# A change to a kernel

A Trainium2 kernel in raw Bass. Each change is traced through the code before it is run; then its result is given, and at the end why.

## The inputs

The reference program's inputs, by name, type and shape:

~~~text
L0_attn_hidden_states: float32 [4, 512, 256]
L0_attn_Wq: float32 [256, 256]
L0_attn_bq: float32 [256]
L0_attn_Wk: float32 [256, 64]
L0_attn_bk: float32 [64]
L0_attn_Wv: float32 [256, 64]
L0_attn_bv: float32 [64]
L0_attn_Wo: float32 [256, 256]
L0_attn_bo: float32 [256]
L0_ffn_ln_w: float32 [256]
L0_ffn_ff_ln_w: float32 [256]
L0_ffn_wq: float32 [256, 2048]
L0_ffn_wk: float32 [256, 512]
L0_ffn_wv: float32 [256, 512]
L0_ffn_wo: float32 [2048, 256]
L0_ffn_wg: float32 [256, 16]
L0_ffn_w1: float32 [16, 256, 256]
L0_ffn_w3: float32 [16, 256, 256]
L0_ffn_w2: float32 [16, 256, 256]
L1_attn_q_kernel: float32 [256, 2048]
L1_attn_k_kernel: float32 [256, 512]
L1_attn_v_kernel: float32 [256, 512]
L1_attn_out_kernel: float32 [2048, 256]
L1_ffn_in_gamma: float32 [256]
L1_ffn_in_beta: float32 [256]
L1_ffn_agg_w: float32 [256, 256]
L1_ffn_agg_b: float32 [256]
L1_ffn_pn_gamma: float32 [256]
L1_ffn_pn_beta: float32 [256]
L1_ffn_d1_w: float32 [256, 1024]
L1_ffn_d1_b: float32 [1024]
L1_ffn_d2_w: float32 [1024, 256]
L1_ffn_d2_b: float32 [256]
L1_ffn_bc_w: float32 [256, 256]
L1_ffn_bc_b: float32 [256]
L1_ffn_gate_w: float32 [256, 256]
L1_ffn_gate_b: float32 [256]
L1_ffn_out_gamma: float32 [256]
L1_ffn_out_beta: float32 [256]
~~~

## The kernel

This version passes the check below. Parts that the changes do not touch are left out, as marked.

~~~python
import itertools
import numpy as np
import concourse.bass as bass
from concourse import mybir
from contextlib import ExitStack
P = 128
B, S, D = 4, 512, 256
T = S // P
NT = B * T
KC = D // P
E, TOPK, H = 16, 4, 256
HC = H // P
KV = 4
# ... lines 14 to 18 left out
QW = 512
KW = 128
# ... lines 21 to 43 left out
        self.sem, self.n = sem, 0
    def up(self, by=1):
        self.n += by
        return (self, self.n)
# ... lines 48 to 52 left out
    def wait_ge(self, *values):
        flat, most = list(values), {}
        while flat:
            v = flat.pop()
            if isinstance(v, list):
                flat.extend(v)
            elif v is not None and v[1] > max(self.met.get(v[0], 0), most.get(v[0], 0)):
                most[v[0]] = v[1]
        for count, value in most.items():
            self.eng.wait_ge(count.sem, value)
            self.met[count] = value
class Own:
    def __init__(self, made):
        self.made, self.n = made, 0
    def turn(self):
        self.n += 1
        return (self.made, self.n - 1)
# ... lines 70 to 73 left out
        self.before, self.full, self.free = (bank.empty, bank.uses - 1), (bank.filled, bank.uses), (bank.empty, bank.uses)
# ... lines 75 to 80 left out
    def take(self):
        self.n += 1
        return Use(self.banks[(self.n - 1) % len(self.banks)])
class Slot:
    def __init__(self, ap, after):
        self.ap, self.after, self.users = ap, after, []
class Ring:
    def __init__(self, aps):
        self.slots, self.n = [Slot(a, []) for a in aps], 0
    def take(self):
        i = self.n % len(self.slots)
        self.slots[i] = Slot(self.slots[i].ap, self.slots[i].users)
        self.n += 1
        return self.slots[i]
class Step:
    def __init__(self, kind, of=None):
        self.kind, self.of = kind, of
# ... lines 98 to 103 left out
def cols(c0, n):
    return slice(c0, c0 + n)
class Plan:
    def __init__(self, nc, io, out, ctx):
        self.nc, self.io, self.out, self.ctx = nc, io, out, ctx
        self.order = []
        self.scalar_made, self.vector_made, self.pool_made = (self.count(n) for n in ("scalar_made", "vector_made", "pool_made"))
        banks = [ctx.enter_context(nc.psum_tensor(f"bank{i}", [P, BANK], F32)) for i in range(8)]
# ... lines 112 to 114 left out
        self.ident = top("ident", [P, P])
# ... lines 116 to 123 left out
        self.earlier, self.every = top("earlier", [P, P], BF16), top("every", [P, P], BF16)
# ... lines 125 to 136 left out
        def sb(name, shape, dt=F32):
            return stack.enter_context(self.nc.sbuf_tensor(f"{prefix}_{name}", shape, dt, side=side))
        return sb
    def step(self, kind, of=None):
        s = Step(kind, of)
        self.order.append(s)
        return s
# ... lines 144 to 146 left out
        s.made = [self.pool_made.up() for _ in range(2)]
# ... lines 148 to 160 left out
        s.after = [(b.empty, b.uses) for b in self.banks]
# ... lines 162 to 169 left out
        s.count, s.after = self.stage_loaded[i], slot.after
        slot.loaded = s.count.up(16 * len(pieces))
        return slot
    def split(self, slot, width, hi, lo, after=None, view=lambda a: a):
        s = self.step("split")
        s.raw, s.hi, s.lo, s.loaded, s.after = view(slot.ap[:, 0:width]), hi, lo, slot.loaded, after
        s.hi_made, s.lo_made = self.scalar_made.up(), self.pool_made.up()
        slot.users.append(s.lo_made)
        return s.lo_made
    def norm_buffers(self, sb, name, parts=P, tiles=T):
# ... lines 180 to 187 left out
        s.norm, s.tiles, s.eps, s.ready, s.after = norm, tiles, eps, ready, norm.read
# ... lines 189 to 193 left out
    def feature_major(self, srcs, ready, ring, hi, lo, scale=None, scale_ready=None, after=None):
        made, turned = [], []
# ... lines 196 to 206 left out
    def attention(self, ph, wide, roomy, ahead):
        nc, io = self.nc, self.io
        stack = ExitStack()
        sb = self.allocator(stack, f"p{ph}", ("left", "right")[ph % 2])
        A = Phase()
        A.wide = wide
        A.hd = hd = 128 if wide else 64
        A.nk = nk = KW // hd
# ... lines 215 to 217 left out
        A.scale = 1.0 / float(np.sqrt(hd))
# ... lines 219 to 232 left out
        A.n_all = sb("n_tiles", [P, 4 * D])
# ... lines 234 to 236 left out
        A.w_hi, A.w_lo = (sb(f"w_{s}", [P, 2, KC * WQKV], F32R) for s in ("hi", "lo"))
        A.o_hi, A.o_lo = (sb(f"o_{s}", [P, 2, KV * D], F32R) for s in ("hi", "lo"))
        A.cs, A.sn = sb("cos", [P, T, hd]), sb("sin", [P, T, hd])
        A.lnw = sb("lnw", [P, KC])
        A.mask = sb("mask", [P, 2 * P if wide else S], BF16)
# ... lines 242 to 244 left out
        s.after, s.count = fence, self.count(f"p{ph}_const")
        s.cos, s.sin = (io["rope1_cos"], io["rope1_sin"]) if wide else (io["rope0_cos"], io["rope0_sin"])
        s.norm_w = None if wide else io["L0_ffn_ln_w"]
        A.const = s.count.up(32 if wide else 48)
        s.zeroed, A.masked = self.pool_made.up(), self.pool_made.up()
        if wide:
            A.masked = self.pool_made.up()
        w_ready, o_ready, w_used, o_used = {}, {}, {}, {}
# ... lines 253 to 260 left out
            self.fence()
        A.aT_hi, A.aT_lo = (sb(f"aT_{s}", [P, B, KC, S], F32R) for s in ("hi", "lo"))
        rope_a = Ring([sb(f"rope_a{i}", [P, QW + KW])[:, :] for i in range(2)])
        rope_b = Ring([sb(f"rope_b{i}", [P, QW + KW])[:, :] for i in range(1)])
        tm = Ring([sb(f"tm{i}", [P, QW + nk * P])[:, :] for i in range(2)])
        v_sb = Ring([sb(f"v{i}", [P, T, KW])[:, :, :] for i in range(3)])
        q_st = Ring([sb(f"q{i}", [P, 8, P], F32R)[:, :, :] for i in range(5)])
# ... lines 268 to 274 stand in the diff
        n_tile = Ring([A.n_all[:, i * D:(i + 1) * D] for i in range(4)])
        if wide:
            sring, tring, wring = (Banks(self.banks[i:j]) for i, j in ((0, 2), (2, 4), (4, 8)))
        else:
            sring, tring = Banks(self.banks[0:4]), Banks(self.banks[4:8])
            wring = tring
        aT_ready, r2_read = {}, [None]
# ... lines 282 to 309 left out
        def prepare(c, b, unit):
# ... lines 311 to 315 left out
            rotated = {}
# ... lines 317 to 321 left out
        def products_of(c, b, unit, t, rotated):
            s = self.step("q_product", A)
            s.c, s.b, s.t, s.use, s.ready = c, b, t, wring.take(), [aT_ready[b], w_ready[c]]
            qb = s.use
            yield
            s = self.step("q_rotate", A)
            s.c, s.b, s.t, s.qb, s.kb, s.ready = c, b, t, qb, wring.take(), [aT_ready[b], w_ready[c]]
# ... lines 329 to 350 stand in the diff
            s.use, s.q = wring.take(), q_st.take()
            s.hi_made = self.scalar_made.up()
            yield
            k = self.step("k_turn", A)
            k.t, k.tm, k.q, k.q_use, k.q_hi = t, s.tm, s.q, s.use, s.hi_made
            k.use, k.k, k.hi_made = wring.take(), unit.k, self.scalar_made.up()
            s.tm.users.append(k.use.full)
            yield
            lo = self.step("k_low", A)
# ... lines 360 to 385 left out
        def exponentials():
            for sc in waiting:
                s = self.step("exp", A)
                s.o, s.j, s.use, s.prob, s.max_made = sc.o, sc.j, sc.use, sc.prob, sc.max_made
                sc.o.exps.append(sc.use.free)
            waiting.clear()
        def normalise(o):
            s = self.step("normalise", A)
            s.o, s.exps = o, o.exps
            s.inverted = self.vector_made.up()
# ... lines 396 to 401 stand in the diff
            if kt == o.nkt - 1:
                for pr in o.probs:
                    pr.users.append(s.use.full)
            o.prT.append(s.prT)
# ... lines 406 to 428 stand in the diff
            s.i = o.b * T + o.t
            s.res_ready = self.res_ready[s.i]
            self.res_ready[s.i] = s.use.free
            if not wide and o.c == NU - 1:
                done.append(s.i)
                if o.t % 2 or o.b == B - 1 and o.t == 2:
                    routing.append(self.route(self.routed, list(done), wring, 0 if (o.b, o.t) == (B - 1, T - 1) else 3))
                    done.clear()
# ... lines 437 to 445 left out
        made = Phase()
# ... lines 447 to 449 left out
        prev = settled = full = None
        pend = []
        for n_u, (c, b) in enumerate(units):
            unit = made
# ... lines 454 to 473 left out
            if not wide and (c, b) == (NU - 1, 0):
                self.routed = self.router(ph, A.rows, A.n_all, [x.users for x in n_tile.slots] + [self.sorted_clear], self.sorted_clear)
            for t, g in steps:
                if (t, g) == steps[-1] and c == 0 and b + 2 < B:
                    next(normed[b + 2])
                cur = group(c, b, unit, t, g)
                nturn = prev.nkt if prev else 0
# ... lines 481 to 491 stand in the diff
                    project_out(settled)
                    settled = None
                beside()
                if not wide:
                    scores(cur, 2, 3)
                for kt in range(0, min(2, nturn)):
                    turn(prev, kt)
# ... lines 499 to 504 stand in the diff
                    weighed = None
                for kt in range(2, nturn):
                    turn(prev, kt)
                exponentials()
                if wide:
                    scores(cur, 3)
                    exponentials()
                beside()
                settled = weighed
                pend = pend + [prev] if prev else []
                full = None
                if prev and prev.g == nk - 1:
                    full, pend = pend, []
                if g == nk - 1:
                    unit.q[t].users.append(cur.scored)
                prev = cur
            unit.k.users.append(cur.scored)
            for _ in back:
# ... lines 523 to 534 stand in the diff
        s = self.step("blank", A)
        s.zeroed, A.blanked = self.pool_made.up(), self.vector_made.up()
        s.after = self.tables_made
        A.blank_count = self.count(f"p{ph}_blanked")
    def clear(self, A, e):
        s = self.step("clear", A)
        s.e, s.after = e, self.sorted_read
# ... lines 542 to 561 left out
        s.count, s.after, s.tables = self.count(f"p{ph}_lnw"), w_free, self.tables_made
# ... lines 563 to 569 left out
        R.free = w_free
# ... lines 571 to 579 left out
        s.tiles, s.ready, s.after = tiles, [self.res_ready[i] for i in tiles], R.read.norm
# ... lines 581 to 593 left out
        s.n, s.padded, s.after = n, padded, R.read.norm
# ... lines 595 to 601 left out
        s.slots, s.ready, s.use = slots, made, ring.take()
        turn = s.use
        yield
        s = self.step("route_turned", R)
        s.n, s.use, s.hT = n, turn, R.hT.take()
# ... lines 607 to 609 left out
        s.n, s.hT, s.ready, s.use = n, hT, turn.free, ring.take()
# ... lines 611 to 614 left out
        s.n, s.use, s.after = n, logits, R.read.small
# ... lines 616 to 622 left out
        s.n, s.ready, s.use = n, picked, ring.take()
# ... lines 624 to 626 left out
        s.n, s.use, s.counted, s.slots, s.exped, s.place = n, ranks, R.counted, slots, exped, R.place.take()
# ... lines 628 to 630 left out
        s.inverted, s.placed = self.vector_made.up(), self.vector_made.up()
        s.gated = [self.vector_made.up() for _ in tiles]
        R.counted, R.read.small = s.use.free, [s.placed, s.use.free]
        ready = [s.placed, s.gated]
        yield
        s = self.step("route_send", R)
        s.slots, s.place, s.ready, s.clear = slots, place, ready, R.clear
# ... lines 638 to 649 left out
        sb = self.allocator(stack, f"p{ph}", ("left", "right")[ph % 2])
        yield
        A = Phase()
        R = self.routed
        fence = self.fence()
        A.w = sb("w", [P, E, EW])
        A.jump = sb("jump", [P, TOPK * TOPK - 1])
        A.upto = sb("upto", [P, E, E])
        A.day = sb("day", [P, 2])
        A.start = sb("start", [P, 2, E])
        A.iota = sb("iota", [P, 2 + 2 * E + TOPK * TOPK - 1], I32)
# ... lines 661 to 666 left out
        A.gate = sb("gate", [P, LATER])
        A.pick = sb("pick", [P, E])
        A.over = sb("over", [P, E, TOPK * TOPK - 1])
        A.cnt, A.ov, A.end, A.beg, A.lo, A.inn, A.w1 = (sb(n, [P, E]) for n in ("cnt", "ov", "end", "beg", "lo", "inn", "w1"))
        A.cum = sb("cum", [P, E, E])
        A.three, A.sums, A.list = sb("three", [P, 3, E]), sb("sums", [P, 3]), sb("list", [P, 2])
        A.li = sb("li", [1, 2 * P], I32)
        A.which = sb("which", [P, LATER + 1, E], BF16)
        A.one = sb("one", [P, LATER + 1, E])
        A.xin = sb("xin", [P, NT, D])
        upring, turnring, yring = Banks(self.banks[0:2]), Banks(self.banks[2:6]), Banks(self.banks[6:8])
        A.w_count = [self.count(f"p{ph}_w{e}") for e in range(E)]
# ... lines 679 to 681 left out
        s.after = fence
        s.upto = [self.pool_made.up() for _ in range(2)]
        s.iotas = [self.pool_made.up() for _ in range(5)]
        A.tables = [self.vector_made.up() for _ in range(3)]
# ... lines 686 to 737 left out
        A.add_count, A.added = [self.count(f"p{ph}_add{i}") for i in range(2)], [list(R.all_saved), list(self.saved)]
# ... lines 739 to 781 left out
    def small_attention(self, ph, ahead):
        io = self.io
        stack = ExitStack()
        sb = self.allocator(stack, f"p{ph}", ("left", "right")[ph % 2])
        A = Phase()
# ... lines 787 to 789 left out
        A.w_hi, A.w_lo = (sb(f"w_{s}", [P, KC, WW], F32R) for s in ("hi", "lo"))
        A.b_raw, A.sign, A.fill = sb("b_raw", [2, QK]), sb("sign", [2, 1]), sb("fill", [2, S])
        A.b_hi, A.b_st, A.ones = sb("b_hi", [2, QK], F32R), sb("b_st", [2, QK], F32R), sb("ones", [2, S], F32R)
        A.bv, A.bo = sb("bv", [P, KD]), sb("bo", [P, D])
# ... lines 794 to 800 left out
        s.after, s.count = self.boundary, self.count(f"p{ph}_const")
# ... lines 802 to 812 left out
        s.parts = [(lambda a, f=to: f(a[:, :]), lambda a, f=x: f(a[:, :])) for to, x in (by_group(0, D), by_group(D, KD))]
# ... lines 814 to 819 left out
        A.q_st = [sb(f"q_st{i}", [P, SKV, S], F32R) for i in range(2)]
        A.k_st = [sb(f"k_st{i}", [P, SKV, S], F32R) for i in range(2)]
        v_aug = Ring([sb(f"v_aug{i}", [P, T, SKV, VR])[:, :, :, :] for i in range(2)])
        s = self.step("small_ones", A)
        s.after, s.ones, s.count = fence, ones, self.count(f"p{ph}_ones")
# ... lines 825 to 833 left out
        prT = Ring([sb(f"prT{i}", [P, S])[:, :] for i in range(12)])
# ... lines 835 to 837 left out
        oT_hi, oT_lo = (Ring([sb(f"oT_{s}{i}", [P, KC, S], F32R)[:, :, :] for i in range(1)]) for s in ("hi", "lo"))
        norms = [self.norm_buffers(sb, f"ln{b}") for b in range(B)]
        n_tile = Ring([sb(f"n_tile{i}", [P, D])[:, :] for i in range(4)])
        sring, tring = Banks(self.banks[0:3]), Banks(self.banks[3:6])
        oring, wring, first_ring = Banks(self.banks[6:7]), Banks(self.banks[7:8]), Banks(self.banks[3:6] + self.banks[7:8])
# ... lines 843 to 954 left out
        def attend(b, qt):
# ... lines 956 to 958 left out
            def value(kv, kt, exps, ob, half):
# ... lines 960 to 966 left out
                weighed = s.use.full if kt == T - 1 else self.values_weighed.up()
# ... lines 968 to 982 left out
            for g in range(2):
                kv = qt * 2 + g
                ob = []
                for kt in range(T):
                    exps = []
# ... lines 988 to 999 left out
        def tail(b):
            oh, ol = oT_hi.take(), oT_lo.take()
            otm = o_tm_of[b]
            o_ready, turned = [], None
# ... lines 1004 to 1052 left out
    def thought(self, ph, final, roomy, ahead):
# ... lines 1054 to 1090 left out
        wring, cring = Banks(self.banks[0:6]), Banks(self.banks[6:8])
# ... lines 1092 to 1106 left out
        def gates(b):
            layer_norm(norm, [b * T + t for t in range(T - 1)])
            yield
            hi, lo = uT_hi.take(), uT_lo.take()
# ... lines 1111 to 1246 left out
def tensor_program(pe, plan):
    w = Gate(pe)
    ident = plan.ident
    experts_at = {e: e * EW for e in range(E)}
    w.wait_ge(plan.constants_made)
    for s in plan.order:
# ... lines 1253 to 1255 left out
        elif s.kind == "feature":
            w.wait_ge(s.use.before)
# ... lines 1258 to 1261 left out
        elif s.kind in ("q_product", "q_rotate"):
# ... lines 1263 to 1266 left out
            w.wait_ge(use.before, *s.ready)
            for k in range(KC):
                hi, lo = A.aT_hi[:, s.b, k, tok], A.aT_lo[:, s.b, k, tok]
# ... lines 1270 to 1273 left out
        elif s.kind == "q_turn":
            w.wait_ge(s.use.before, s.ready)
# ... lines 1276 to 1278 left out
        elif s.kind == "k_turn":
            w.wait_ge(s.use.before)
# ... lines 1281 to 1283 left out
        elif s.kind == "scores":
# ... lines 1285 to 1288 left out
            w.wait_ge(*(h.use.before for h in s.heads), *s.ready)
# ... lines 1290 to 1295 left out
                        ins.then_inc(h.use.full[0].sem)
        elif s.kind == "turn":
            o = s.o
            w.wait_ge(s.use.before)
            for j in range(KV):
                w.wait_ge(o.norms[j])
                ins = pe.transpose(s.use.ap[:, j * P:(j + 1) * P], o.probs[j].ap[:, s.kt * P:(s.kt + 1) * P], ident[:, :])
# ... lines 1303 to 1308 stand in the diff
                    w.wait_ge(o.prT_made[kt], o.u.v_made[o.t])
                    ins = pe.matmul(s.use.ap[cols(o.g * A.hd, A.hd), :], o.u.v.ap[:, o.k0 + kt, cols(o.g * A.hd, A.hd)],
                                    o.prT[kt].ap, start=kt == 0, stop=kt == first.nkt - 1)
            ins.then_inc(s.use.full[0].sem)
        elif s.kind == "project_out":
            c = s.o.c
            ohi = A.o_hi[:, c % 2, :].rearrange("p (j n) -> p j n", j=KV)
            olo = A.o_lo[:, c % 2, :].rearrange("p (j n) -> p j n", j=KV)
            out = s.use.ap[:, 0:D]
            w.wait_ge(s.use.before, *s.ready)
            for j in range(KV):
                hi, lo = s.hi.ap[:, cols(j * P, P)], s.lo.ap[:, cols(j * P, P)]
# ... lines 1321 to 1324 left out
        elif s.kind == "small_product":
            part, out = cols(s.c0, s.width), s.use.ap[0:s.width, :]
            w.wait_ge(s.use.before, *s.ready)
# ... lines 1328 to 1334 left out
        elif s.kind == "small_values":
            tok, part, out = cols(s.t * P, P), cols(D + KD, KD), s.use.ap[:, s.t * KD:(s.t + 1) * KD]
            w.wait_ge(s.use.before)
# ... lines 1338 to 1343 left out
        elif s.kind == "maximum":
            w.wait_ge(s.use.before, *s.ready)
# ... lines 1346 to 1348 left out
        elif s.kind == "store_maxima":
            w.wait_ge(s.use.before, s.lo, s.hi)
# ... lines 1351 to 1353 left out
        elif s.kind == "attend":
            rows = cols(s.r * RT, ROWS + 2)
            w.wait_ge(s.use.before, s.ready)
            pe.matmul(s.use.ap, A.k_st[s.b % 2][rows, s.kv, cols(s.kt * P, P)], A.q_st[s.b % 2][rows, s.kv, :],
                      start=True, stop=True).then_inc(s.use.full[0].sem)
        elif s.kind == "value":
            w.wait_ge(s.use.before, A.zeroed, *s.v_ready)
# ... lines 1361 to 1441 left out
        elif s.kind == "list_spread":
            w.wait_ge(s.turned.before, s.counted[-1])
# ... lines 1444 to 1446 left out
            for i, use in enumerate(s.uses):
                w.wait_ge(use.before, s.whiched)
# ... lines 1449 to 1451 left out
        elif s.kind == "block_turn":
            o = s.o
            w.wait_ge(o.turned.before, o.loaded)
# ... lines 1455 to 1457 left out
        elif s.kind == "block_up":
            o, k = s.o, s.half
            at = experts_at[o.i]
            w.wait_ge(o.up.before, o.turned.free, s.w_ready)
# ... lines 1462 to 1469 left out
        elif s.kind == "block_aturn":
            o = s.o
            w.wait_ge(o.at.before, o.up.free)
# ... lines 1473 to 1475 left out
        elif s.kind == "block_down":
            o = s.o
            at = experts_at[o.i]
            w.wait_ge(o.down.before, o.at.free)
# ... lines 1480 to 1483 left out
def scalar_program(act, plan):
    w = Gate(act)
    made = plan.scalar_made.sem
    for s in plan.order:
# ... lines 1488 to 1490 left out
        elif s.kind == "split":
            w.wait_ge(s.loaded, s.after)
            act.activation(s.hi, s.raw, ACT.Copy).then_inc(made)
        elif s.kind == "feature":
            w.wait_ge(s.use.full, *s.after)
            act.activation(s.hi, s.use.ap, ACT.Copy, scale=s.scale).then_inc(made)
        elif s.kind == "normed":
            for t, i in enumerate(s.tiles):
# ... lines 1499 to 1506 stand in the diff
        elif s.kind == "k_turn":
            w.wait_ge(s.use.full, s.k.after)
            act.activation(s.k.ap[:, 0, 0:A.nk, cols(s.t * P, P)], s.use.ap[:, 0:A.nk * P].rearrange("p (g n) -> p g n", g=A.nk),
                           ACT.Copy, scale=A.scale).then_inc(made)
        elif s.kind == "exp":
            sm, j = s.o.sm.ap, s.j
            w.wait_ge(s.max_made, s.prob.after, s.o.sm.after)
            act.activation(s.prob.ap[:, 0:s.o.w], s.use.ap[:, 0:s.o.w], ACT.Exp, bias=sm[:, 0, j:j + 1], scale=-1.0,
                           accum_out=sm[:, 1, j:j + 1]).then_inc(s.use.free[0].sem)
# ... lines 1516 to 1524 stand in the diff
            for out, x in s.parts:
                act.activation(out(A.b_hi), x(A.b_raw), ACT.Copy).then_inc(made)
        elif s.kind == "small_parts":
            r = slice(0, s.width)
            w.wait_ge(s.use.full, s.pp.after)
            act.activation(s.pp.ap[r, 0, :], s.use.ap[r, :], ACT.Copy, scale=s.sc).then_inc(made)
        elif s.kind == "store_maxima":
            w.wait_ge(s.use.full, s.after)
            act.activation(A.nm_p[s.qt % 2][:, :], s.use.ap[0:16, :], ACT.Copy).then_inc(s.use.free[0].sem)
# ... lines 1534 to 1536 left out
        elif s.kind == "value" and s.o:
            w.wait_ge(s.use.full, s.o.after)
            act.activation(s.o.ap, s.use.ap, ACT.Copy).then_inc(s.use.free[0].sem)
        elif s.kind == "thought_columns":
            w.wait_ge(s.use.full, s.after)
            act.activation(A.tT[:, :, :], s.use.ap[:, 0:KC * B].rearrange("p (k b) -> p k b", k=KC),
                           ACT.Copy).then_inc(s.use.free[0].sem)
# ... lines 1544 to 1550 left out
        elif s.kind == "broadcast":
            w.wait_ge(s.use.full)
            act.activation(A.bcast[:, s.b, :], s.use.ap[:, 0:D], ACT.Copy).then_inc(s.use.free[0].sem)
# ... lines 1554 to 1559 left out
        elif s.kind == "route_turned":
            n = s.n * D
            w.wait_ge(s.use.full, s.hT.after)
            act.activation(s.hT.ap[:, 0:n], s.use.ap[:, 0:n], ACT.Copy).then_inc(s.use.free[0].sem)
# ... lines 1564 to 1566 left out
        elif s.kind == "list_spread":
            for i, use in enumerate(s.uses):
                n = (LATER + 1) // 2
                w.wait_ge(use.full)
                act.activation(A.one[:, i * n:(i + 1) * n, :].rearrange("p d e -> p (d e)"), use.ap,
                               ACT.Copy).then_inc(use.free[0].sem)
        elif s.kind == "block_turn":
            o = s.o
            w.wait_ge(o.turned.full, o.hT.after)
            act.activation(o.hT.ap, o.turned.ap[:, 0:D], ACT.Copy).then_inc(o.turned.free[0].sem)
# ... lines 1577 to 1580 left out
def vector_program(dve, plan):
# ... lines 1582 to 1584 left out
    for s in plan.order:
# ... lines 1586 to 1599 left out
        elif s.kind == "feature":
            w.wait_ge(s.hi_made, *s.after)
            dve.scalar_tensor_tensor(s.lo, s.use.ap, s.scale, s.hi.bitcast(F32), ALU.mult, ALU.subtract).then_inc(s.use.free[0].sem)
        elif s.kind == "normed":
            n = s.norm
            w.wait_ge(s.rooted, s.r2_read)
            dve.tensor_tensor(A.r2[:, :], n.mv[:, :, 1], n.rs[:, :], ALU.mult).then_inc(made)
            w.wait_ge(s.squared[0])
            dve.tensor_tensor(n.ve[:, :], A.r2[:, :], n.rs[:, :], ALU.mult).then_inc(made)
            w.wait_ge(s.squared[1])
            dve.tensor_scalar(n.ve[:, :], n.ve[:, :], RMS_EPS, None, ALU.add).then_inc(made)
            for t, i in enumerate(s.tiles):
                w.wait_ge(s.saved, s.ready[t])
                dve.tensor_scalar(res[:, i, :], res[:, i, :], n.mv[:, t, 0:1], n.rs[:, t:t + 1],
                                  ALU.subtract, ALU.mult).then_inc(made)
        elif s.kind == "normed_wide":
            n = s.norm
            for t, i in enumerate(s.tiles):
                w.wait_ge(s.rooted, s.ready[t], s.slots[t].after)
                dve.tensor_scalar(s.slots[t].ap, res[:, i, :], n.mv[:, t, 0:1], n.rs[:, t:t + 1],
                                  ALU.subtract, ALU.mult).then_inc(made)
        elif s.kind in ("q_rotate", "k_rotate"):
            hd, hf = A.hd, A.hd // 2
            use, width, at = (s.qb, QW, 0) if s.kind == "q_rotate" else (s.kb, KW, QW)
            heads = width // hd
            x = use.ap[:, 0:width].rearrange("p (h d) -> p h d", d=hd)
            a = s.ra.ap[:, at:at + width].rearrange("p (h d) -> p h d", d=hd)
            b = s.rb.ap[:, at:at + width].rearrange("p (h d) -> p h d", d=hd)
            c_all = A.cs[:, s.t, 0:hd].unsqueeze(1).to_broadcast([P, heads, hd])
            s_left = A.sn[:, s.t, 0:hf].unsqueeze(1).to_broadcast([P, heads, hf])
            s_right = A.sn[:, s.t, hf:hd].unsqueeze(1).to_broadcast([P, heads, hf])
            w.wait_ge(use.full, A.const, s.ra.after)
# ... lines 1632 to 1639 stand in the diff
            dve.tensor_tensor(s.q.ap[:, 4:8, :], x, s.q.ap[:, 0:4, :].bitcast(F32), ALU.subtract).then_inc(s.q_use.free[0].sem)
        elif s.kind == "k_low":
            tok = cols(s.t * P, P)
            w.wait_ge(s.hi_made, s.k.after)
            dve.scalar_tensor_tensor(s.k.ap[:, 1, 0:A.nk, tok], s.use.ap[:, 0:A.nk * P].rearrange("p (g n) -> p g n", g=A.nk),
                                     A.scale, s.k.ap[:, 0, 0:A.nk, tok].bitcast(F32),
                                     ALU.mult, ALU.subtract).then_inc(s.use.free[0].sem)
        elif s.kind == "scores":
            o = s.o
            w.wait_ge(A.masked)
            for h in s.heads:
                x = h.use.ap[:, 0:o.w]
                w.wait_ge(h.use.full, o.sm.after)
                dve.tensor_tensor_reduce(x, x, A.mask[:, A.mask.shape[1] - o.w:], -1.0, FAR, ALU.add, ALU.min,
                                         o.sm.ap[:, 0, h.j:h.j + 1]).then_inc(made)
        elif s.kind == "normalise":
            o = s.o
            w.wait_ge(*s.exps)
            dve.reciprocal(o.sm.ap[:, 2, :], o.sm.ap[:, 1, :]).then_inc(made)
            w.wait_ge(s.inverted)
# ... lines 1660 to 1665 stand in the diff
        elif s.kind == "project_out":
            w.wait_ge(s.use.full, s.res_ready)
            dve.tensor_tensor(res[:, s.i, :], s.use.ap[:, 0:D], res[:, s.i, :], ALU.add).then_inc(s.use.free[0].sem)
        elif s.kind == "small_normed":
            n, t = s.norm, s.t
            w.wait_ge(s.rooted, s.ready, s.slot.after)
            dve.tensor_scalar(s.slot.ap, res[:, s.i, :], n.mv[:, t, 0:1], n.rs[:, t:t + 1],
                              ALU.subtract, ALU.mult).then_inc(made)
        elif s.kind == "small_bias":
            for made_hi, (out, x) in zip(s.rounded, s.parts):
                w.wait_ge(made_hi, s.signed, s.loaded)
                dve.scalar_tensor_tensor(out(A.b_st), out(A.b_hi).bitcast(F32), A.sign[:, 0:1], x(A.b_raw), ALU.mult, ALU.add).then_inc(made)
        elif s.kind == "small_parts":
            r = slice(0, s.width)
            w.wait_ge(s.hi_made)
            dve.scalar_tensor_tensor(s.pp.ap[r, 1, :], s.use.ap[r, :], s.sc, s.pp.ap[r, 0, :].bitcast(F32),
                                     ALU.mult, ALU.subtract).then_inc(s.use.free[0].sem)
# ... lines 1683 to 1692 left out
        elif s.kind == "store_maxima":
# ... lines 1694 to 1698 left out
            dve.tensor_tensor(two[:, :, :, 1, :], x, A.nm_hi[:, :, :, :].bitcast(F32), ALU.subtract).then_inc(made)
        elif s.kind == "finish":
# ... lines 1701 to 1703 left out
            dve.reciprocal(rr, view[:, :, :, SD]).then_inc(made)
            w.wait_ge(s.inverted)
            dve.tensor_tensor(dst, view[:, :, :, 0:SD], rr.unsqueeze(3).to_broadcast([P, T, KV, SD]), ALU.mult).then_inc(s.use.free[0].sem)
# ... lines 1707 to 1709 left out
        elif s.kind == "thought_normed":
            n = s.norm
            for t, i in enumerate(s.tiles):
                w.wait_ge(s.rooted, s.ready[t])
                dve.tensor_scalar(A.u[:, i, :], res[:, i, :], n.mv[:, t, 0:1], n.rs[:, t:t + 1],
                                  ALU.subtract, ALU.mult).then_inc(made)
# ... lines 1716 to 1718 left out
        elif s.kind == "thought_ln":
            n = s.norm
            w.wait_ge(s.loaded, s.aggregated)
            dve.scalar_tensor_tensor(s.dst, s.src, n.mv[:, 0, 0:1], s.gamma[:, :], ALU.subtract, ALU.mult).then_inc(made)
# ... lines 1723 to 1828 left out
            def step():
                t = next(done)
                return t
# ... lines 1832 to 1893 left out
def pool_program(pool, plan):
    w = Gate(pool)
    made = plan.pool_made.sem
    own = Own(plan.pool_made)
    for s in plan.order:
# ... lines 1899 to 1901 left out
        elif s.kind == "constants":
            w.wait_ge(own.turn())
            pool.memset(plan.ident[:, :], 0.0).then_inc(made)
            w.wait_ge(s.zeroed)
            w.wait_ge(own.turn())
            pool.affine_select(out=plan.ident[:, :], in_=plan.ident[:, :], compare_op=ALU.not_equal, fill=1.0, base=0,
                               pattern=[[-1, P]], channel_multiplier=1).then_inc(made)
            w.wait_ge(own.turn())
            pool.memset(plan.half[:, :], -0.5).then_inc(made)
            w.wait_ge(own.turn())
            pool.memset(plan.every[:, :], 1.0).then_inc(made)
            w.wait_ge(own.turn())
            pool.memset(plan.earlier[:, :], 1.0).then_inc(made)
            w.wait_ge(own.turn())
            pool.affine_select(out=plan.earlier[:, :], in_=plan.earlier[:, :], compare_op=ALU.is_gt, fill=0.0, base=0,
                               pattern=[[1, P]], channel_multiplier=-1).then_inc(made)
            w.wait_ge(own.turn())
            pool.iota(plan.row_ids[:, :], [[CAP, E]], 1, 0).then_inc(made)
            w.wait_ge(own.turn())
            pool.iota(plan.token[:, :], [[P, NT + 1]], 0, 1).then_inc(made)
        elif s.kind == "split":
            w.wait_ge(s.hi_made)
            w.wait_ge(own.turn())
            pool.tensor_tensor(s.lo, s.raw, s.hi.bitcast(F32), ALU.subtract).then_inc(made)
        elif s.kind == "statistics":
            n = s.norm
            w.wait_ge(s.padded)
            w.wait_ge(own.turn())
            pool.tensor_tensor(n.rs[:, :], n.ve[:, :], plan.half[0:n.p, 0:n.n], ALU.pow).then_inc(made)
        elif s.kind == "attention_constants":
            w.wait_ge(own.turn())
            pool.memset(A.mask[:, :], 0.0).then_inc(made)
            w.wait_ge(s.zeroed)
            w.wait_ge(own.turn())
# ... lines 1936 to 1938 left out
            if A.wide:
                w.wait_ge(own.turn())
                pool.affine_select(out=A.mask[:, :P], in_=A.mask[:, :P], compare_op=ALU.is_ge, fill=NEG, base=0,
                                   pattern=[[1, P]], channel_multiplier=-1).then_inc(made)
        elif s.kind == "normed":
            w.wait_ge(s.squared[2])
            w.wait_ge(own.turn())
            pool.tensor_tensor(A.r2[:, :], s.norm.ve[:, :], plan.half[:, 0:T], ALU.pow).then_inc(made)
        elif s.kind == "k_rotate":
            nk, hd = A.nk, A.hd
            w.wait_ge(s.qb.free, s.tm.after)
            w.wait_ge(own.turn())
            pool.tensor_tensor(s.tm.ap[:, 0:QW], s.ra.ap[:, 0:QW], s.rb.ap[:, 0:QW], ALU.add).then_inc(made)
# ... lines 1952 to 1960 stand in the diff
            w.wait_ge(own.turn())
            pool.memset(A.sign[:, :], -1.0).then_inc(made)
            w.wait_ge(own.turn())
            pool.memset(A.sign[0:1, :], 0.0).then_inc(made)
        elif s.kind == "small_fills":
            for i, v in enumerate(s.v_aug):
                w.wait_ge(own.turn())
                pool.memset(v, 0.0).then_inc(made)
                w.wait_ge(s.v_zeroed[i])
                w.wait_ge(own.turn())
                pool.memset(v[:, :, :, SD], 1.0).then_inc(made)
            w.wait_ge(own.turn())
# ... lines 1973 to 1979 left out
        elif s.kind == "small_out":
            w.wait_ge(s.use.free, s.const)
            w.wait_ge(own.turn())
            pool.tensor_tensor(plan.res[:, s.i, :], plan.res[:, s.i, :], A.bo[:, :], ALU.add).then_inc(made)
        elif s.kind == "thought_constants":
            w.wait_ge(own.turn())
            pool.memset(A.sel[:, :, :], 0.0).then_inc(made)
            w.wait_ge(s.zeroed)
            w.wait_ge(own.turn())
            pool.affine_select(out=A.sel[:, :, :], in_=A.sel[:, :, :], compare_op=ALU.not_equal, fill=1.0, base=0,
                               pattern=[[-1, B], [0, P]], channel_multiplier=1).then_inc(made)
        elif s.kind == "gate_bias":
            w.wait_ge(*s.ready)
            for i in s.tiles:
                w.wait_ge(own.turn())
                pool.tensor_tensor(plan.res[:, i, :], plan.res[:, i, :], A.ob[:, :], ALU.add).then_inc(made)
        elif s.kind == "weight":
            w.wait_ge(*s.ready)
            for i in range(s.b * T, (s.b + 1) * T):
                w.wait_ge(own.turn())
                pool.tensor_tensor(A.gt[:, i, :], A.gt[:, i, :], A.bcast[:, s.b, :], ALU.mult).then_inc(made)
        elif s.kind == "blank":
            w.wait_ge(own.turn())
# ... lines 2003 to 2005 left out
        elif s.kind == "route_root":
            n = s.n
            w.wait_ge(s.padded, s.after, own.turn())
# ... lines 2009 to 2194 left out
~~~

## The check

Each version is built for the chip and then run in the instruction-level simulator with its race detector on. The run must end, and the outputs must be finite and agree with the reference within bounds. A version can fail by a data race, a semaphore race, a deadlock, NaN or inf, wrong values, a read of memory that it has not written, or a refusal by the build. The simulator fills memory that was never written with NaN and refuses most reads of bytes that still belong to an earlier tile.

## Change 1, to the kernel above

~~~diff
--- before.py
+++ after.py
@@ -268,7 +268,10 @@
         k_st = Ring([sb(f"k{i}", [P, 2, 2, S], F32R)[:, :, :, :] for i in range(2)])
         prob = Ring([sb(f"prob{i}", [P, S])[:, :] for i in range(8)])
         prT = Ring([sb(f"prT{i}", [P, KV * P])[:, :] for i in range(8)])
-        oT_hi, oT_lo = (Ring([sb(f"oT_{s}{i}", [P, KV * P], F32R)[:, :] for i in range(2)]) for s in ("hi", "lo"))
+        oT_hi, oT_lo = (Ring([sb(f"oT_{s}{i}", [P, KV * P], F32R)[:, :] for i in range(2 if wide else 1)]) for s in ("hi", "lo"))
+        if not wide:
+            oT = Ring([sb("oT", [P, KV * P])[:, :]])
+            inverse = Ring([sb(f"inverse{i}", [P, nk, KV])[:, :, :] for i in range(3)])
         small = Ring([sb(f"small{i}", [P, 3, KV])[:, :, :] for i in range(3)])
         norm = self.norm_buffers(sb, "ln")
         A.r2 = sb("rms", [P, T])
@@ -329,22 +332,18 @@
             s.ra, s.rb, s.tm = rope_a.take(), rope_b.take(), tm.take()
             kb = s.kb
             w_used[c] = kb.full
+            v = self.step("v_copy", A)
+            v.t, v.kb, v.v, v.made = t, kb, unit.v, self.scalar_made.up()
+            unit.v_made.append(v.made)
             yield
             k = self.step("k_rotate", A)
-            k.t, k.kb, k.qb, k.ra, k.rb, k.tm = t, kb, qb, s.ra, s.rb, s.tm
-            k.rotated = self.vector_made.up()
+            k.t, k.kb, k.qb, k.ra, k.rb, k.tm, k.v_made = t, kb, qb, s.ra, s.rb, s.tm, v.made
             k.q_sum, k.k_sum = self.pool_made.up(), self.pool_made.up()
             s.ra.users.append(k.k_sum)
             s.rb.users.append(k.k_sum)
             rotated[t] = s.tm, k.k_sum
-            if wide:
-                yield
-            v = self.step("v_copy", A)
-            v.t, v.kb, v.v, v.rotated = t, kb, unit.v, k.rotated
-            unit.v_made.append(kb.free)
             yield
-            if not wide:
-                yield
+            yield
         def turned_of(unit, t, rotated):
             s = self.step("q_turn", A)
             s.tm, s.ready = rotated
@@ -396,6 +395,17 @@
             o.norms = [self.vector_made.up() for _ in range(KV)]
             o.sm.users.append(o.norms[-1])
             o.prT, o.prT_made = [], []
+        def invert(o):
+            s = self.step("invert", A)
+            if o.g == 0:
+                o.inverse = inverse.take()
+            else:
+                o.inverse = pend[-1].inverse
+            s.o, s.exps, s.inverse = o, o.exps, o.inverse
+            o.inverted = self.vector_made.up()
+            o.sm.users.append(o.inverted)
+            o.norms = o.exps
+            o.prT, o.prT_made = [], []
         def turn(o, kt):
             s = self.step("turn", A)
             s.o, s.kt, s.use, s.prT = o, kt, tring.take(), prT.take()
@@ -406,23 +416,41 @@
             o.prT_made.append(s.use.free)
         def weigh(os):
             s = self.step("weigh", A)
-            s.os, s.use, s.hi, s.lo = os, wring.take(), oT_hi.take(), oT_lo.take()
-            s.hi_made = self.scalar_made.up()
+            s.os, s.spread = os, None
+            if not wide:
+                s.spread, s.inverse, s.inverted = wring.take(), os[0].inverse, [o.inverted for o in os]
+                s.inverse.users.append(s.spread.full)
+            s.use = wring.take()
+            if wide:
+                s.hi, s.lo, s.hi_made = oT_hi.take(), oT_lo.take(), self.scalar_made.up()
             for o in os:
                 for x in o.prT:
                     x.users.append(s.use.full)
                 if o.g == nk - 1 and o.t == T - 1:
                     o.u.v.users.append(s.use.full)
             return s
+        def divide(wd):
+            s = self.step("divide", A)
+            s.use, s.spread = wd.use, wd.spread
+            s.x = wd.x = oT.take()
         def low_parts(wd):
-            s = self.step("low_parts", A)
-            s.use, s.hi, s.lo, s.hi_made = wd.use, wd.hi, wd.lo, wd.hi_made
+            if wide:
+                s = self.step("low_parts", A)
+                s.use, s.hi, s.lo, s.hi_made = wd.use, wd.hi, wd.lo, wd.hi_made
+                wd.made = wd.use.free
+            else:
+                s = self.step("parts", A)
+                s.x, s.divided = wd.x, wd.spread.free
+                s.hi, s.lo = wd.hi, wd.lo = oT_hi.take(), oT_lo.take()
+                s.hi_made, s.lo_made = self.scalar_made.up(), self.pool_made.up()
+                wd.x.users.append(s.lo_made)
+                wd.made = s.lo_made
             return wd
         def project_out(wd):
             o = wd.os[0]
             s = self.step("project_out", A)
             s.o, s.hi, s.lo, s.use = o, wd.hi, wd.lo, wring.take()
-            s.ready = [wd.use.free, o_ready[o.c]]
+            s.ready = [wd.made, o_ready[o.c]]
             wd.hi.users.append(s.use.full)
             wd.lo.users.append(s.use.full)
             o_used[o.c] = s.use.full
@@ -481,11 +509,11 @@
                 scores(cur, *((0,) if wide else (0, 1)))
                 weighed = weigh(full) if full else None
                 if prev:
-                    normalise(prev)
+                    (normalise if wide else invert)(prev)
                 beside()
                 exponentials()
                 if weighed:
-                    weighed = low_parts(weighed)
+                    (low_parts if wide else divide)(weighed)
                 if wide:
                     scores(cur, 1)
                 if settled:
@@ -499,6 +527,8 @@
                 exponentials()
                 if wide:
                     scores(cur, 2)
+                elif weighed:
+                    low_parts(weighed)
                 beside()
                 if wide and weighed:
                     project_out(weighed)
@@ -523,12 +553,14 @@
                 pass
         if settled:
             project_out(settled)
-        if full:
-            project_out(low_parts(weigh(full)))
-        normalise(prev)
+        (normalise if wide else invert)(prev)
         for kt in range(prev.nkt):
             turn(prev, kt)
-        project_out(low_parts(weigh(pend + [prev])))
+        for os in ([full] if full else []) + [pend + [prev]]:
+            weighed = weigh(os)
+            if not wide:
+                divide(weighed)
+            project_out(low_parts(weighed))
         self.routing = itertools.chain(*routing)
         stack.close()
     def blank_rows(self, A, ph):
@@ -1303,6 +1335,13 @@
             ins.then_inc(s.use.full[0].sem)
         elif s.kind == "weigh":
             first = s.os[0]
+            if s.spread:
+                w.wait_ge(s.spread.before, *s.inverted)
+                for j in range(KV):
+                    for g in range(A.nk):
+                        ins = pe.matmul(s.spread.ap[cols(g * A.hd, A.hd), j * P:(j + 1) * P],
+                                        s.inverse.ap[:, g, j:j + 1].to_broadcast([P, A.hd]), ident[:, :], start=True, stop=True)
+                ins.then_inc(s.spread.full[0].sem)
             w.wait_ge(s.use.before)
             for kt in range(first.nkt):
                 for o in s.os:
@@ -1499,8 +1538,8 @@
                 w.wait_ge(s.centred[t], s.rms, s.slots[t].after)
                 act.activation(s.slots[t].ap, plan.res[:, i, :], ACT.Copy, scale=A.r2[:, t:t + 1]).then_inc(made)
         elif s.kind == "v_copy":
-            w.wait_ge(s.rotated, s.v.after)
-            act.activation(s.v.ap[:, s.t, :], s.kb.ap[:, KW:2 * KW], ACT.Copy).then_inc(s.kb.free[0].sem)
+            w.wait_ge(s.kb.full, s.v.after)
+            act.activation(s.v.ap[:, s.t, :], s.kb.ap[:, KW:2 * KW], ACT.Copy).then_inc(made)
         elif s.kind == "q_turn":
             w.wait_ge(s.use.full, s.q.after)
             act.activation(s.q.ap[:, 0:4, :], s.use.ap.rearrange("p (j n) -> p j n", j=QW // P), ACT.Copy).then_inc(made)
@@ -1516,9 +1555,15 @@
         elif s.kind == "turn":
             w.wait_ge(s.use.full, s.prT.after)
             act.activation(s.prT.ap, s.use.ap, ACT.Copy).then_inc(s.use.free[0].sem)
-        elif s.kind == "weigh":
+        elif s.kind == "weigh" and A.wide:
             w.wait_ge(s.use.full, s.hi.after)
             act.activation(s.hi.ap, s.use.ap, ACT.Copy).then_inc(made)
+        elif s.kind == "divide":
+            w.wait_ge(s.use.full, s.x.after)
+            act.activation(s.x.ap, s.use.ap, ACT.Copy).then_inc(s.use.free[0].sem)
+        elif s.kind == "parts":
+            w.wait_ge(s.divided, s.hi.after)
+            act.activation(s.hi.ap, s.x.ap, ACT.Copy).then_inc(made)
         elif s.kind == "small_bias":
             w.wait_ge(s.loaded, s.filled)
             act.activation(A.ones[:, :], A.fill[:, :], ACT.Copy).then_inc(made)
@@ -1632,8 +1677,9 @@
             dve.tensor_tensor(a, x, c_all, ALU.mult)
             w.wait_ge(s.rb.after)
             dve.tensor_tensor(b[:, :, 0:hf], x[:, :, hf:hd], s_left, ALU.mult)
-            ins = dve.tensor_tensor(b[:, :, hf:hd], x[:, :, 0:hf], s_right, ALU.mult)
-            ins.then_inc(s.qb.free[0].sem if s.kind == "q_rotate" else made)
+            if s.kind == "k_rotate":
+                w.wait_ge(s.v_made)
+            dve.tensor_tensor(b[:, :, hf:hd], x[:, :, 0:hf], s_right, ALU.mult).then_inc(use.free[0].sem)
         elif s.kind == "k_turn":
             x = s.q_use.ap.rearrange("p (j n) -> p j n", j=QW // P)
             w.wait_ge(s.q_hi, s.q.after)
@@ -1660,6 +1706,13 @@
             for j in range(KV):
                 dve.tensor_scalar(o.probs[j].ap[:, 0:o.w], o.probs[j].ap[:, 0:o.w], o.sm.ap[:, 2, j:j + 1], None,
                                   ALU.mult).then_inc(made)
+        elif s.kind == "invert":
+            o = s.o
+            w.wait_ge(*s.exps, s.inverse.after)
+            dve.reciprocal(s.inverse.ap[:, o.g, :], o.sm.ap[:, 1, :]).then_inc(made)
+        elif s.kind == "divide":
+            w.wait_ge(s.spread.full, s.use.free)
+            dve.tensor_tensor(s.x.ap, s.x.ap, s.spread.ap, ALU.mult).then_inc(s.spread.free[0].sem)
         elif s.kind == "low_parts":
             w.wait_ge(s.hi_made, s.lo.after)
             dve.tensor_tensor(s.lo.ap, s.use.ap, s.hi.ap.bitcast(F32), ALU.subtract).then_inc(s.use.free[0].sem)
@@ -1952,9 +2005,13 @@
             to = s.tm.ap[:, QW:QW + nk * P].rearrange("p (g r d) -> p g r d", g=nk, r=nk)
             a, b = (x.ap[:, QW:QW + KW].rearrange("p (g d) -> p g d", g=nk).unsqueeze(2).to_broadcast([P, nk, nk, hd])
                     for x in (s.ra, s.rb))
-            w.wait_ge(s.rotated)
+            w.wait_ge(s.kb.free)
             w.wait_ge(own.turn())
             pool.tensor_tensor(to, a, b, ALU.add).then_inc(made)
+        elif s.kind == "parts":
+            w.wait_ge(s.hi_made, s.lo.after)
+            w.wait_ge(own.turn())
+            pool.tensor_tensor(s.lo.ap, s.x.ap, s.hi.ap.bitcast(F32), ALU.subtract).then_inc(made)
         elif s.kind == "small_bias":
             w.wait_ge(own.turn())
             pool.memset(A.fill[:, :], 1.0).then_inc(made)
~~~

### Trace

1. The diff in order.
- Rings: for narrow, `oT_hi`/`oT_lo` drop from 2 slots to 1, and `oT` (1 slot) and `inverse` (3 slots) are added.
- `products_of`: `v_copy` moves ahead of `k_rotate` and gets a `scalar_made` count. `rotated` disappears, and four yields remain on both paths.
- `invert` replaces `normalise` for narrow.
- `weigh` takes an extra bank, `spread`. `divide` and `parts` are new, and `project_out` waits on `wd.made`.
- Loop and tail are reordered.
- Engines: spread matmuls on PE, `v_copy`, `divide` and `parts` on ACT, `kb.free` moved to DVE, `invert` and `divide` on DVE, `parts` on Pool.

2. Space. Narrow loses two F32R tiles of 512 columns (4096 bytes per partition). It gains `oT` at 2048 bytes and three `inverse` tiles of 2*4*4 = 32 bytes of data. Even with padding the total does not grow, so no refusal comes from here.

3. Counts.
- `v.made` is taken with `self.scalar_made.up()` at the step's creation, and ACT now ends `v_copy` with `.then_inc(made)`: one for one, in plan order.
- `k.rotated` took one `vector_made`. Both it and its increment are gone.
- `invert` takes one count and its `dve.reciprocal` gives one.
- `parts` takes one scalar and one Pool count and gives both, and Pool calls `own.turn()` once.
- Wide `weigh` still takes `hi_made`, and `elif s.kind == "weigh" and A.wide` still gives it. The counts agree.

4. Who frees `kb`? Formerly ACT did, after `rotated`. Now the last DVE multiply does `.then_inc(use.free[0].sem)`, with `use = s.kb` in `k_rotate` and `s.qb` in `q_rotate`. It first does `w.wait_ge(s.v_made)`, so one increment covers both readers. Pool's `w.wait_ge(s.kb.free)` replaces `s.rotated`, and `k.kb` is set. PE cannot overwrite the bank early.

5. Are the two readers of `kb` ordered with each other? ACT reads columns 128 to 255 after `s.kb.full`. DVE's first two `k_rotate` multiplies read columns 0 to 127 after `use.full`. Only the third waits for `v_made`. The old `w.wait_ge(s.rotated, s.v.after)` is removed, so two reads by ACT and DVE in one bank are unordered. The Trainium skill's PSUM page says that such reads can collide on silicon, reads against reads included. No bytes are written by either, so neither a value nor a read-write pair is exposed. In plan order `v_copy` stands with `q_rotate`, one yield earlier, and DVE first does three `q_rotate` multiplies on another bank, so overlap is unlikely but not excluded. This stays open as the main risk: the printed lines do not show whether the check counts two reads as a conflict.

6. Does `v_copy` before `k_rotate` make a cycle? ACT needs `kb.full` from the same step's PE part and `s.v.after`, from a unit three back. DVE's wait on `v_made` points to an earlier step. No cycle.

7. Inverse slots, with nk = 128 // 64 = 2.
- First trip: cur (0,0), no `prev`.
- Cur (0,1): `prev` is (0,0), so `invert` takes slot 0, and `pend` becomes [(0,0)].
- Cur (1,0): `prev` is (0,1), `pend[-1]` is (0,0), slot 0 again; then `full` is the pair.
- Cur (1,1): `weigh(full)` reads slot 0, and `invert` of (1,0) takes slot 1.
- Last: the tail inverts (last,1) with `pend` = [(last,0)].

At most two slots are live of three. `s.inverse.users.append(s.spread.full)` guards reuse, and both rows g = 0 and 1 are written before PE passes `*s.inverted`.

8. Are exps complete when read? `exponentials()` runs after scores 0,1 and again after 2,3, so all four heads of `prev` are in `o.exps` by the next iteration. `o.norms = o.exps` gives `turn` four entries in head order. The `sm` slot is released by `o.inverted`, after every exp. Probabilities are no longer rewritten, so transposing them after exp is ordered.

9. Spread arithmetic. The stationary operand is [128, 64] with one value repeated; the moving operand is `ident`. Output row m, column n is inverse[n], at partitions g*64 and columns j*128. `weigh` writes the same layout: group by partitions, head and query by columns. Each spread matmul has `start=True, stop=True`. By the same page, a start clears bits of its bank and quadrants, not data, and none accumulates later. Operands are fp32 in SBUF and the output is one 2048-byte bank. The values are right.

10. Bank ring: `wring = tring`, four banks. Let `q_product` take bank n at the last `beside`. `weigh` takes n+1 and n+2, and `q_rotate` takes n+3 at the next `beside`, so no wrap onto a held bank. If `q_rotate` came first, kb is n, `weigh` n+1 and n+2, then `k_rotate` frees kb. From `weigh` to `divide` stand one `beside` and the exps; a single bank there leaves spread untouched. A pair of turns already took two banks between besides. The body of `beside` is left out, so routing's takes cannot be counted.

11. Divide chain. ACT copies `use` to `oT` after `s.x.after` and gives `use.free`. DVE waits `s.spread.full, s.use.free` and multiplies in place, with one PSUM input only. ACT `parts` waits `s.divided`, which is `spread.free`. Pool waits `hi_made` and reads SBUF only. `lo_made` releases `oT`, and `project_out` waits on it.

12. Single `oT_hi` slot: pair p is projected at (p+2,0), and pair p+1's `parts` come at (p+2,1). The users list already holds `use.full`. In the tail, `project_out(settled)` precedes the last `parts`. No forward wait.

13. Tail. For narrow the last `prev` in the loop has g = 0, so `full` is None. For wide, turning before `weigh(full)` holds extra `prT` slots. If each group has two tiles, as a 2*P mask suggests, that is four of eight. `prT` for narrow peaks at 4 + 4 = 8, after `weigh` has released the previous pair.

14. Weighing. Counts, slots, values and operands close. The riskiest new access is the `v_copy` read of `kb` beside DVE's. Its effect on reuse is closed by `w.wait_ge(s.v_made)` before the increment of `kb.free`, while the read-read overlap itself is not closed. The forecast is a pass, with a bank conflict as the first alternative, and a cycle in the unseen routing takes behind it.

Verdict before the run: it passes the check (chance of passing: 58 in 100).

### Result

The version failed with a data race.

~~~text
PsumBankConflict: PSUM bank conflict (core 0): Activation READ(bank7) and the earlier DVE READ(bank7) both use PSUM bank 7, partitions 0-31, and nothing orders them: the earlier instruction is DVE instruction #25 and engine Activation is only synchronized with DVE instructions through #20.
Prior Instruction I-6403 : DVE TensorTensor out=[dt.float32@p0_rope_b0_set+512:[[640, 128], [64, 2], [1, 32]]] in=[dt.float32@bank7_set+32:[[512, 128], [64, 2], [1, 32]], dt.float32@p0_sin_set:[[256, 128], [0, 2], [1, 32]]] op=AluOpType.mult 
Current Instruction I-19544 : ACT Activation wait:S[bank7_filled]>=1 out=[dt.float32@p0_v0_set:[[512, 128], [1, 128]]] in=[dt.float32@bank7_set+128:[[512, 128], [1, 128]], 0, 1, 0] func=ActivationFunctionType.Copy  update:S[scalar_made]++1
~~~

## Trying a fix

Step 5 found this. DVE #25 is the second `k_rotate` multiply (`bank7_set+32`); the Activation is `v_copy` (`bank7_set+128`), synchronized with DVE only through #20. `w.wait_ge(s.v_made)` must precede DVE's first read of `kb`, not its third; `kb.free` then still covers both readers.

~~~diff
--- before.py
+++ after.py
@@ -1675,9 +1675,9 @@
             s_right = A.sn[:, s.t, hf:hd].unsqueeze(1).to_broadcast([P, heads, hf])
             w.wait_ge(use.full, A.const, s.ra.after)
+            if s.kind == "k_rotate":
+                w.wait_ge(s.v_made)
             dve.tensor_tensor(a, x, c_all, ALU.mult)
             w.wait_ge(s.rb.after)
             dve.tensor_tensor(b[:, :, 0:hf], x[:, :, hf:hd], s_left, ALU.mult)
-            if s.kind == "k_rotate":
-                w.wait_ge(s.v_made)
             dve.tensor_tensor(b[:, :, hf:hd], x[:, :, 0:hf], s_right, ALU.mult).then_inc(use.free[0].sem)
         elif s.kind == "k_turn":
~~~

All three DVE reads of `kb` now follow the completed `v_copy`, so bank 7 has no unordered pair of readers. No count or byte changes. `v_copy` waits for PE and an older weighing, never for these multiplies, so the earlier wait adds no cycle. What remains is a fault that the first one hid, chiefly the extra `spread` bank among the routing takes in the left-out body of `beside`; a pass is more likely. Chance of passing: 83 in 100.

The patched version passed the check.

The run confirms that waiting for `s.v_made` ahead of `k_rotate`'s first read clears the reported conflict; the patched version was not run on a chip. It cures the fault and adds no wait, since the existing one is moved. It gives up the overlap of `v_copy` with DVE's first two `k_rotate` multiplies and keeps the rest of the change. The forecast's `spread` risk rested on the left-out body of `beside`; the pass shows no such fault.

## Why change 1 failed

The deciding rule is on the Trainium skill's PSUM page: two engines may not touch one bank and quadrant at once, reads included. The passing kernel kept it through `s.rotated`, which DVE's third multiply raised and ACT awaited. By that page, overlap on a chip raises `PSUM_COLLISION` and colliding readers mostly get wrong data; this kernel's overlap there is not run.

The trace in hindsight. Step 5 found the pair and recited the rule, then set it aside. Its sentence "No bytes are written by either, so neither a value nor a read-write pair is exposed" is false as to the value: the PSUM page says colliding readers mostly get wrong data, with ScalarE-read against VectorE-read measured.

It also called overlap unlikely because DVE first does three `q_rotate` multiplies. That is timing, not order: on the ACT side, `w.wait_ge(s.kb.full, s.v.after)` names only the matmul and the old slot users.

It left open whether the check counts two reads, although the page includes reads against reads. Step 14 then ranked an unclosed conflict below a pass.

Step 4's claim about reuse holds: the single DVE increment of `kb.free` covers both readers. It answers when the bank may be overwritten, which is a different question from whether its readers overlap. The patched version keeps that increment and moves only the wait.

To carry over. When a change lets two engines access the same PSUM bank in the same 32-partition quadrant, reads included, require an order between them, by a wait or a chain of waits, that puts the first access of the later engine after the last access of the earlier one. A wait placed before the last of several reads orders only that read and what follows it, such as the freeing of the bank; the reads ahead of it stay unordered.
